# A change to a kernel

A Trainium2 kernel in raw Bass. Each change is traced through the code before it is run; then its result is given, and at the end why.

## The inputs

From the reference program:

~~~python
kernel_name = 'mk_cond_seq_d4_seqx_r4_dba1d1'
~~~

The reference program's inputs, by name, type and shape:

~~~text
x: float32 [16, 256, 256]
cond_1024: float32 [16, 256]
L0_cond_ln_g: float32 [256]
L0_cond_ln_b: float32 [256]
L0_cond_W1: float32 [256, 256]
L0_cond_b1: float32 [256]
L0_cond_W2: float32 [256, 8192]
L0_cond_b2: float32 [8192]
L1_cond_adaln_mamba_w: float32 [256, 768]
L1_cond_adaln_mamba_b: float32 [768]
L1_cond_adaln_mlp_w: float32 [256, 768]
L1_cond_adaln_mlp_b: float32 [768]
L1_cond_mlp_w1: float32 [256, 512]
L1_cond_mlp_w2: float32 [256, 512]
L1_cond_mlp_w3: float32 [512, 256]
L1_cond_fwd_in_w: float32 [256, 1024]
L1_cond_fwd_xproj_w: float32 [512, 640]
L1_cond_fwd_dt_bias: float32 [512]
L1_cond_fwd_A_log: float32 [512, 64]
L1_cond_fwd_D: float32 [512]
L1_cond_fwd_out_w: float32 [512, 256]
L1_cond_bwd_in_w: float32 [256, 1024]
L1_cond_bwd_xproj_w: float32 [512, 640]
L1_cond_bwd_dt_bias: float32 [512]
L1_cond_bwd_A_log: float32 [512, 64]
L1_cond_bwd_D: float32 [512]
L1_cond_bwd_out_w: float32 [512, 256]
L2_cond_W_mod: float32 [256, 1536]
L2_cond_b_mod: float32 [1536]
L2_cond_W_qkv: float32 [256, 3072]
L2_cond_W_out: float32 [1024, 256]
L2_cond_b_out: float32 [256]
L2_cond_W1: float32 [256, 1024]
L2_cond_b1: float32 [1024]
L2_cond_W2: float32 [1024, 256]
L2_cond_b2: float32 [256]
L3_cond_Wqkv: float32 [256, 768]
L3_cond_bqkv: float32 [768]
L3_cond_Wproj: float32 [256, 256]
L3_cond_bproj: float32 [256]
L3_cond_W1: float32 [256, 1024]
L3_cond_b1: float32 [1024]
L3_cond_W2: float32 [1024, 256]
L3_cond_b2: float32 [256]
L3_cond_Wt: float32 [256, 1536]
L3_cond_bt: float32 [1536]
L3_cond_g1: float32 [256]
L3_cond_be1: float32 [256]
L3_cond_g2: float32 [256]
L3_cond_be2: float32 [256]
~~~

## The kernel

This version passes the check below. Parts that the changes do not touch are left out, as marked.

~~~python
import numpy as np
from contextlib import ExitStack
import concourse.bass as bass
from concourse import mybir
F32 = mybir.dt.float32
BF16 = mybir.dt.bfloat16
ALU = mybir.AluOpType
ACT = mybir.ActivationFunctionType
AX = mybir.AxisListType
P = 128
NB, T, D = 16, 256, 256
PAIR = 2
UNITS = NB // PAIR
# ... lines 14 to 19 left out
PARTS = 3
ROWS = PARTS * PARTS * PAIR
TC = T // P
TS = 64
Q = 4
QR = P // Q
EPS = 1e-5
H = 16
# ... lines 28 to 30 left out
VEC = {}
def _columns():
    at = 0
# ... lines 34 to 42 left out
MOD = {n: 2 * k for k, n in enumerate(
# ... lines 44 to 47 left out
def wait(eng, sem, value):
    if isinstance(value, int) and value <= 0:
        return
    eng.wait_ge(sem, value)
# ... lines 52 to 54 left out
def over_units(eng, body, count=UNITS):
# ... lines 56 to 58 left out
def conditioning(nc, ctx, io, keep, scratch):
    sems = []
    with ExitStack() as c:
        def sb(name, shape, dt=F32):
            return c.enter_context(nc.sbuf_tensor(name, shape, dt))
        def sem(name):
            sems.append(nc.alloc_semaphore(name="c_" + name))
            return sems[-1]
# ... lines 67 to 89 left out
        small_in, w1_in, w2_in, wm_in, a_in = (sem(n) for n in ("small_in", "w1_in", "w2_in", "wm_in", "a_in"))
# ... lines 91 to 94 left out
        bb_out, a_out, exp_done, az_zero, split_v, split_a, one_done, fold, eps_set = (
            sem(n) for n in ("bbout", "aout", "exp", "azz", "splitv", "splita", "one", "fold", "eps"))
        with nc.Block() as block:
            @block.sync
            def _(sp):
# ... lines 100 to 104 left out
                at = 0
# ... lines 106 to 190 left out
            def _(dve):
# ... lines 192 to 241 left out
                for m in range(8):
                    dve.wait_ge(bb_mm, m + 1)
                    dve.tensor_tensor(wbb[:, m * 512:(m + 1) * 512], pw[0:NB, 1 + m % 3, :],
                                      b2b[:, m * 512:(m + 1) * 512], ALU.add).then_inc(bb_done, 1)
    release(nc, sems)
def prepare(nc, ctx, io, keep, scratch):
    sems = []
    with ExitStack() as c:
        def sb(name, shape, dt=F32):
            return c.enter_context(nc.sbuf_tensor("p_" + name, shape, dt))
        def sem(name):
            sems.append(nc.alloc_semaphore(name="p_" + name))
            return sems[-1]
        vec, mod, wa = keep["vec"], keep["mod"], keep["wa"]
        ones = sb("ones", [P, P])
        ident = sb("ident", [P, P])
# ... lines 258 to 288 left out
        s = {n: sem(n) for n in names}
        with nc.Block() as block:
            @block.sync
            def _(sp):
# ... lines 293 to 303 left out
                def unit(i, last=False):
                    wait(sp, s["x1_done"], i + 1)
                    sp.dma_start(scratch["X1"][i], x1[:]).then_inc(s["x1_out"], 16)
                    if not last:
                        load(i + 1)
                    for r in range(2):
                        k = 2 * i + r
                        wait(sp, s["sz_done"], k + 1)
                        sp.dma_start(scratch["SZ"][r, i], sz[:]).then_inc(s["sz_out"], 16)
                        wait(sp, s["skip_done"], IC * k + IC)
                        sp.dma_start(scratch["SK"][r, i], skip[:]).then_inc(s["skip_out"], 16)
                        wait(sp, s["cs_done"], 2 * k + 2)
                        sp.dma_start(scratch["C2"][r, i], cs[:]).then_inc(s["cs_out"], 16)
# ... lines 317 to 336 left out
                sp.wait_ge(s["x1_out"], 16 * UNITS)
                for n in ("sz_out", "skip_out", "cs_out"):
                    sp.wait_ge(s[n], 32 * UNITS)
                sp.wait_ge(s["bz_out"], 32 * PARTS * PARTS * UNITS)
                for n in ("dp_out", "up_out"):
                    sp.wait_ge(s[n], 32 * IC * UNITS)
            @block.gpsimd
            def _(pool):
                pool.memset(ident[:], 0.0).then_inc(s["z1"], 1)
                pool.wait_ge(s["z1"], 1)
                pool.affine_select(out=ident[:], in_=ident[:], compare_op=ALU.not_equal, fill=1.0, base=0,
                                   pattern=[[-1, P]], channel_multiplier=1).then_inc(s["const"], 1)
                def unit(i):
                    for r in range(2):
# ... lines 351 to 354 left out
                        pool.tensor_tensor(u[:], dt_[:], xs[:], ALU.mult).then_inc(s["u_done"], 1)
                over_units(pool, unit)
            @block.tensor
            def _(pe):
                pe.wait_ge(s["w_in"], 16 * 8)
                pe.wait_ge(s["const"], 2)
# ... lines 361 to 447 left out
            def _(act):
                def unit(i):
                    wait(act, s["low1_mm"], i + 1)
                    act.copy(low[:, 0, :], g0[0:RANK, 0, :]).then_inc(s["low1_done"], 1)
# ... lines 452 to 454 left out
                    act.copy(low[:, 1, :], g0[0:RANK, 1, :]).then_inc(s["low2_done"], 1)
# ... lines 456 to 461 left out
                    act.activation(rstd[:], rstd[:], ACT.Exp, scale=-0.5).then_inc(s["rstd_done"], 1)
# ... lines 463 to 472 left out
                    def softplus(n):
# ... lines 474 to 478 left out
                        act.activation(sp_[:], sp_[:], ACT.Exp, scale=-1.0).then_inc(s["soft_e"], 1)
                        wait(act, s["soft_e"], n + 1)
                        act.activation(sp_[:], sp_[:], ACT.Ln, bias=1.0).then_inc(s["soft_done"], 1)
                    def parts_b(n):
# ... lines 483 to 486 left out
                        for b in range(PAIR):
                            act.copy(bz[:, 0, 2 * b:2 * b + 2, b, :],
# ... lines 489 to 491 left out
                        for b in range(PAIR):
                            act.copy(bz[:, 1, 2 * b:2 * b + 2, b, :], bres[:, 2 * b:2 * b + 2, :]).then_inc(s["bz1"], 1)
                    def parts_dt(n):
                        wait(act, s["dt_done"], n + 1)
                        wait(act, s["dp_out"], 16 * IC * n)
                        act.copy(dp[:, :, 0, :], dt_[:]).then_inc(s["dp0"], 1)
                        wait(act, s["dres"], n + 1)
                        act.copy(dp[:, :, 1, :], pre[:]).then_inc(s["dp1"], 1)
                    def parts_u(n):
                        wait(act, s["ut_mm"], n + 1)
                        wait(act, s["up_out"], 16 * IC * n)
                        act.copy(up[:, 0], g1[:]).then_inc(s["up0"], 1)
                        wait(act, s["ures"], n + 1)
                        act.copy(up[:, 1], sp_[:]).then_inc(s["up1"], 1)
# ... lines 506 to 519 left out
            def _(dve):
                dve.memset(ones[:], 1.0 / D).then_inc(s["const"], 1)
# ... lines 522 to 524 left out
                def unit(i):
# ... lines 526 to 533 left out
                    dve.tensor_tensor(x1[:], x[:], g1[:, 2:4, :], ALU.add).then_inc(s["x1_done"], 1)
                    wait(dve, s["mean_mm"], i + 1)
                    wait(dve, s["x1_done"], i + 1)
                    dve.tensor_tensor(xc[:], x1[:], g0[:, 2, None, :].to_broadcast([P, FC, N]),
                                      ALU.subtract).then_inc(s["xc_done"], 1)
                    wait(dve, s["rstd_done"], i + 1)
                    dve.tensor_tensor(xc[:], xc[:], rstd[:, None, :].to_broadcast([P, FC, N]),
                                      ALU.mult).then_inc(s["xn_done"], 1)
# ... lines 542 to 544 left out
                    for k in range(FC):
                        for b in range(PAIR):
                            dve.tensor_scalar(h[0][:, k, b * T:(b + 1) * T], xc[:, k, b * T:(b + 1) * T],
                                              keep["mb"][:, b, MOD["m_sc"] + k:MOD["m_sc"] + k + 1],
                                              keep["mb"][:, b, MOD["m_sh"] + k:MOD["m_sh"] + k + 1],
                                              ALU.mult, ALU.add).then_inc(s["h_done"], 1)
# ... lines 551 to 553 left out
                    def before_softplus(n, r):
# ... lines 555 to 558 left out
                        for m in range(IC):
                            dve.tensor_scalar(pre[:, m, :], g0[:, m, :], vec[:, db + m:db + m + 1], None,
                                              ALU.add).then_inc(s["pre_done"], 1)
                    def skipped(n, r):
# ... lines 563 to 565 left out
                        for m in range(IC):
                            dve.scalar_tensor_tensor(skip[:, m, :], xs[:, m, :], vec[:, d0 + m:d0 + m + 1],
                                                     sz[:, m, :], ALU.mult, ALU.mult).then_inc(s["skip_done"], 1)
                    def to_dt(n):
# ... lines 570 to 573 left out
                        dve.scalar_tensor_tensor(dt_[:], pre[:], 0.0, sp_[:], ALU.max, ALU.add).then_inc(s["dt_done"], 1)
# ... lines 575 to 603 left out
                        wait(dve, s["dt_done"], n + 1)
                        dve.tensor_tensor(sp_[:], g1[:], up[:, 0], ALU.subtract).then_inc(s["ures"], 1)
                        wait(dve, s["up1"], n + 1)
                        wait(dve, s["ures"], n + 1)
                        dve.tensor_tensor(up[:, 2], sp_[:], up[:, 1], ALU.subtract).then_inc(s["up2"], 1)
                    before_softplus(2 * i, 0)
                    skipped(2 * i, 0)
                    to_dt(2 * i)
                    b_and_c(2 * i)
                    remainders_dt(2 * i)
                    remainders_u(2 * i)
                    before_softplus(2 * i + 1, 1)
                    to_dt(2 * i + 1)
                    remainders_dt(2 * i + 1)
                    skipped(2 * i + 1, 1)
                    b_and_c(2 * i + 1)
                    remainders_u(2 * i + 1)
                over_units(dve, unit)
    release(nc, sems)
def scan(nc, ctx, io, keep, scratch):
    TB = TS
# ... lines 625 to 638 stand in the diff
            return c.enter_context(nc.sbuf_tensor("s_" + name, shape, dt))
# ... lines 640 to 888 stand in the diff
            @block.vector
            def _(dve):
# ... lines 891 to 925 stand in the diff
        self.start = start or {"mm": 0, "v": 0, "a": 0}
        self.names = [n for n, _, _ in jobs]
        self.reader = [e for _, e, _ in jobs]
        self.ring, self.base, self.count = ring, base, len(jobs)
        assert self.count % ring == 0
        self.per = {e: sum(n for _, r, n in jobs if r == e) for e in "va"}
        self.upto = [sum(n for _, r, n in jobs[:k + 1] if r == e) for k, (_, e, _) in enumerate(jobs)]
    def bank(self, name):
        return self.base + self.names.index(name) % self.ring
    def made(self, i, name):
        return self.start["mm"] + i * self.count + self.names.index(name) + 1
    def taken(self, i, name):
        k = self.names.index(name)
        return self.start[self.reader[k]] + i * self.per[self.reader[k]] + self.upto[k]
    def before(self, i, name):
        k = self.names.index(name) - self.ring
        at = i if k >= 0 else i - 1
        return self.reader[k], self.start[self.reader[k]] + at * self.per[self.reader[k]] + self.upto[k]
def finish_scan(nc, ctx, io, keep, scratch):
    sems = []
    with ExitStack() as c:
        def sb(name, shape, dt=F32):
            return c.enter_context(nc.sbuf_tensor("f_" + name, shape, dt))
        def sem(name):
            sems.append(nc.alloc_semaphore(name="f_" + name))
            return sems[-1]
# ... lines 952 to 965 left out
        ps = c.enter_context(nc.psum_tensor("f_ps", [P, 8, 512], F32))
# ... lines 967 to 969 left out
        s = {n: sem(n) for n in ("w_in ones x_in y_in0 y_in1 vec_b mul0 mul1 yg0 yg1 mm taken_v taken_a "
                                 "sq_done ln_done rstd_done xn_done h_done x_out").split()}
        def bank_free(pe, i, name):
            e, value = jobs.before(i, name)
            wait(pe, s["taken_" + e], value)
        with nc.Block() as block:
            @block.sync
            def _(sp):
# ... lines 978 to 981 left out
                def unit(i):
                    for r in range(2):
                        wait(sp, s[f"yg{r}"], i)
                        for m in range(IC):
                            sp.dma_start(y[r][:, m, :].rearrange("p (b t) -> p b t", b=PAIR), scratch["Y"][r, m, i]
                                         ).then_inc(s[f"y_in{r}"], 16)
                        sp.dma_start(sz[r][:], scratch["SZ"][r, i]).then_inc(s[f"y_in{r}"], 16)
                        sp.dma_start(skip[r][:], scratch["SK"][r, i]).then_inc(s[f"y_in{r}"], 16)
                    wait(sp, s["taken_v"], jobs.taken(i - 1, "po1"))
                    sp.dma_start(x[:], scratch["X1"][i]).then_inc(s["x_in"], 16)
# ... lines 992 to 994 left out
                    sp.dma_start(scratch["X2"][bass.ds(i - 1, 1)].rearrange("o p c n -> (o p) c n"), xo[:]
                                 ).then_inc(s["x_out"], 16)
                over_units(sp, unit)
                sp.wait_ge(s["taken_v"], jobs.taken(UNITS - 1, "out1"))
                sp.dma_start(scratch["X2"][UNITS - 1], xo[:]).then_inc(s["x_out"], 16)
                sp.wait_ge(s["x_out"], 16 * UNITS)
            @block.tensor
            def _(pe):
                pe.wait_ge(s["w_in"], 80)
                pe.wait_ge(s["ones"], 1)
                def unit(i):
                    for m in range(FC):
                        bank_free(pe, i, f"po{m}")
                        for r in range(2):
                            wait(pe, s[f"yg{r}"], i + 1)
                            for k in range(IC):
                                mm = pe.matmul(ps[:, jobs.bank(f"po{m}"), :], ow[:, r, k, m * P:(m + 1) * P],
# ... lines 1012 to 1015 left out
                    for k in range(FC):
                        mm = pe.matmul(ps[:, jobs.bank("mean"), :], ones[:], x2[:, k, :], start=(k == 0), stop=(k == FC - 1))
# ... lines 1018 to 1020 left out
                    for k in range(FC):
                        mm = pe.matmul(ps[:, jobs.bank("var"), :], ones[:], sq[:, k, :], start=(k == 0), stop=(k == FC - 1))
                    mm.then_inc(s["mm"], 1)
                    wait(pe, s["h_done"], 4 * i + 4)
                    for m in range(HC):
                        for name, w in ((f"g{m}", w1), (f"l{m}", w2)):
                            bank_free(pe, i, name)
                            for k in range(FC):
                                mm = pe.matmul(ps[:, jobs.bank(name), :], w[:, k, m * P:(m + 1) * P], h[:, k, :],
# ... lines 1030 to 1032 left out
                    for m in range(FC):
                        bank_free(pe, i, f"out{m}")
                        for k in range(HC):
                            mm = pe.matmul(ps[:, jobs.bank(f"out{m}"), :], w3[:, k, m * P:(m + 1) * P], prod[:, k, :],
# ... lines 1037 to 1040 left out
            def _(act):
                def unit(i):
# ... lines 1043 to 1046 left out
                    act.activation(rstd[:], ps[:, jobs.bank("var"), :], ACT.Ln, bias=keep["eps"][:]
                                   ).then_inc(s["taken_a"], 1)
                    wait(act, s["taken_a"], jobs.taken(i, "var"))
                    act.activation(rstd[:], rstd[:], ACT.Exp, scale=-0.5).then_inc(s["rstd_done"], 1)
                    for m in range(HC):
                        wait(act, s["mm"], jobs.made(i, f"g{m}"))
                        act.activation(gate[:, m, :], ps[:, jobs.bank(f"g{m}"), :], ACT.Silu).then_inc(s["taken_a"], 1)
                over_units(act, unit)
            @block.vector
            def _(dve):
                dve.memset(ones[:], 1.0 / D).then_inc(s["ones"], 1)
                def unit(i):
# ... lines 1059 to 1061 left out
                    for r in range(2):
                        wait(dve, s[f"y_in{r}"], 16 * (IC + 2) * (i + 1))
                        dve.tensor_tensor(y[r][:], y[r][:], sz[r][:], ALU.mult).then_inc(s[f"mul{r}"], 1)
# ... lines 1065 to 1067 left out
                        dve.tensor_tensor(out[:, :, ::-1] if r else out, y[r][:].rearrange("p c (b t) -> p (c b) t", t=T),
                                          skip[r][:].rearrange("p c (b t) -> p (c b) t", t=T), ALU.add
# ... lines 1070 to 1072 left out
                    for m in range(FC):
                        wait(dve, s["mm"], jobs.made(i, f"po{m}"))
                        for b in range(PAIR):
                            cols = slice(b * T, (b + 1) * T)
                            ch = MOD["m_g"] + m
                            dve.scalar_tensor_tensor(x2[:, m, cols], ps[:, jobs.bank(f"po{m}"), cols],
                                                     mb[:, b, ch:ch + 1], x[:, m, cols], ALU.mult, ALU.add
# ... lines 1080 to 1082 left out
                    dve.tensor_tensor(xc[:], x2[:], ps[:, jobs.bank("mean"), None, :].to_broadcast([P, FC, N]),
                                      ALU.subtract).then_inc(s["taken_v"], 1)
                    wait(dve, s["rstd_done"], i + 1)
                    dve.tensor_tensor(xc[:], xc[:], rstd[:, None, :].to_broadcast([P, FC, N]), ALU.mult
                                      ).then_inc(s["xn_done"], 1)
                    wait(dve, s["xn_done"], i + 1)
                    for m in range(FC):
                        for b in range(PAIR):
                            cols = slice(b * T, (b + 1) * T)
                            sc, sh = MOD["p_sc"] + m, MOD["p_sh"] + m
                            dve.tensor_scalar(h[:, m, cols], xc[:, m, cols], mb[:, b, sc:sc + 1], mb[:, b, sh:sh + 1],
                                              ALU.mult, ALU.add).then_inc(s["h_done"], 1)
# ... lines 1095 to 1100 left out
                    for m in range(FC):
                        wait(dve, s["mm"], jobs.made(i, f"out{m}"))
                        for b in range(PAIR):
                            cols = slice(b * T, (b + 1) * T)
                            ch = MOD["p_g"] + m
# ... lines 1106 to 1110 left out
def transformer(nc, ctx, io, keep, scratch, layer, x_from, x_to):
    HR, dh = (DH2, DH2) if layer == 2 else (PADH, DH3)
    HT = P // HR
# ... lines 1114 to 1120 left out
    RING = 4
    NORM, TURN, PV = 2, 3, 4
    sems = []
    with ExitStack() as c:
        def sb(name, shape, dt=F32):
            return c.enter_context(nc.sbuf_tensor(f"t{layer}_" + name, shape, dt))
        def sem(name):
            sems.append(nc.alloc_semaphore(name=f"t{layer}_" + name))
            return sems[-1]
# ... lines 1130 to 1134 left out
        ones, ident = sb("ones", [P, P]), sb("ident", [P, P])
# ... lines 1136 to 1156 left out
        s = {n: sem(n) for n in ("w_in ones ident zero x_in vec_b vec_n mm taken_v taken_a sq ln rstd xn h s_mm max exp recip "
# ... lines 1158 to 1162 left out
        before = {"mean1": (7, 1), "var1": (6, 2)}
        def bank(name, i=0):
# ... lines 1165 to 1169 left out
        with nc.Block() as block:
            @block.sync
            def _(sp):
# ... lines 1173 to 1175 left out
                def unit(i):
                    wait(sp, s["x2_done"], 2 * i + 2)
                    sp.dma_start(x[:], x_from[(i + 1) % UNITS]).then_inc(s["x_in"], 16)
# ... lines 1179 to 1181 left out
                sp.wait_ge(s["x_in"], 16 * (UNITS + 1))
                sp.wait_ge(s["x_out"], 16 * UNITS)
            @block.gpsimd
            def _(pool):
                pool.memset(ident[:], 0.0).then_inc(s["ident"], 1)
                pool.wait_ge(s["ident"], 1)
                pool.affine_select(out=ident[:], in_=ident[:], compare_op=ALU.not_equal, fill=1.0, base=0,
                                   pattern=[[-1, P]], channel_multiplier=1).then_inc(s["ident"], 1)
            @block.tensor
            def _(pe):
# ... lines 1192 to 1197 left out
                def scores(i, n):
                    wait(pe, s["exp"], i * HEADS + n - 1)
                    b, tile, lo = n // H, (n % H) // HT, HR * (n % HT)
# ... lines 1201 to 1208 left out
                def turn(i, n):
                    wait(pe, s["norm"], i * HEADS + n + 1)
                    wait(pe, s["pt"], i * HEADS + n - 1)
# ... lines 1212 to 1216 left out
                def values(i, n):
                    wait(pe, s["pt"], i * HEADS + n + 1)
                    b, tile, lo = n // H, n // HT, HR * (n % HT)
# ... lines 1220 to 1228 left out
                pe.wait_ge(s["ident"], 2)
# ... lines 1230 to 1275 left out
            def _(act):
                def norm(i, g):
# ... lines 1278 to 1282 left out
                    act.activation(rstd[:], bank(var, i), ACT.Ln, bias=keep["eps"][:]).then_inc(s["taken_a"], 1)
                    wait(act, s["taken_a"], taken(i, var))
                    act.activation(rstd[:], rstd[:], ACT.Exp, scale=-0.5).then_inc(s["rstd"], 1)
                norm(BEFORE, 1)
                def unit(i):
                    for t in range(N // P):
                        for m in range(VB):
                            wait(act, s["mm"], jobs.made(i, f"v{t}_{m}"))
                            act.copy(vt[:, t, m * 512:(m + 1) * 512], bank(f"v{t}_{m}")).then_inc(s["taken_a"], 1)
                    for n in range(HEADS + TURN):
                        if n < HEADS:
                            at = n % RING
                            wait(act, s["max"], i * HEADS + n + 1)
                            wait(act, s["t_mm"], i * HEADS + n + 1 - RING)
# ... lines 1297 to 1314 left out
            def _(dve):
# ... lines 1316 to 1333 left out
                def residual(i, g, what, m, bias, dst, source, done):
                    wait(dve, s["mm"], jobs.made(i, f"{what}{m}"))
                    wait(dve, s[done], 2 * i + m)
                    for b in range(PAIR):
                        cols = slice(b * T, (b + 1) * T)
                        ch = MOD[steps[g][2] + "_g"] + m
# ... lines 1340 to 1353 left out
                def unit(i):
# ... lines 1355 to 1361 left out
                    for w, dst in (("q", qf), ("k", kf)):
                        for m in range(MT):
# ... lines 1364 to 1366 left out
                            at = VEC[f"b{w}3"][0] + m
                            if layer == 3 and w == "q":
                                for g in range(HT):
                                    lo, hi = HR * g, HR * (g + 1)
# ... lines 1371 to 1378 left out
                    for n in range(HEADS + PV + 1):
                        if NORM <= n < HEADS + NORM:
                            m = n - NORM
                            wait(dve, s["exp"], i * HEADS + m + 1)
                            at = m % RING
# ... lines 1384 to 1395 left out
                        if 0 <= m < HEADS and m % HT == HT - 1:
# ... lines 1397 to 1401 left out
                            if layer == 3:
                                at = VEC["bv3"][0] + col
# ... lines 1404 to 1426 left out
def program(nc, io, out):
# ... lines 1428 to 1434 left out
    scratch = {
# ... lines 1436 to 1447 left out
    with ExitStack() as ctx:
        def sb(name, shape, dt=F32):
            return ctx.enter_context(nc.sbuf_tensor(name, shape, dt))
# ... lines 1451 to 1512 left out
~~~

## The check

Each version is built for the chip and then run in the instruction-level simulator with its race detector on. The run must end, and the outputs must be finite and agree with the reference within bounds. A version can fail by a data race, a semaphore race, a deadlock, NaN or inf, wrong values, a read of memory that it has not written, or a refusal by the build. The simulator fills memory that was never written with NaN and refuses most reads of bytes that still belong to an earlier tile.

## Change 1, to the kernel above

~~~diff
--- before.py
+++ after.py
@@ -625,14 +625,14 @@
     NT = T // TB
     FG = 1024 // TB
     STEPS = P // FG
-    HALVES = TB // 4
     TQ = TB // Q
-    RING = 8
+    RING = 6
+    HB = 3
     SEQS = 2 * IC * UNITS
     W = TB + 1
-    LAG = 3
-    AHEAD = LAG - 1
+    BEHIND = 6
     ROW = P + PAIR
+    LROWS = TB // 4
     sems = []
     with ExitStack() as c:
         def sb(name, shape, dt=F32):
@@ -640,249 +640,250 @@
         def sem(name):
             sems.append(nc.alloc_semaphore(name="s_" + name))
             return sems[-1]
-        hb = [sb(f"h{e}", [P, P, W]) for e in range(2)]
+        hb = [sb(f"h{e}", [P, P, W]) for e in range(HB)]
         decay = [sb(f"decay{e}", [P, FG, W]) for e in range(RING)]
         dl = [sb(f"dl{e}", [P, QR, TB], BF16) for e in range(2)]
         ul = [sb(f"ul{e}", [P, TQ, P], BF16) for e in range(2)]
-        al = sb("al", [P, P, P], BF16)
-        bl = sb("bl", [P, TB, P], BF16)
+        al = [sb(f"al{e}", [P, QR, P], BF16) for e in range(HB)]
+        bl = [sb(f"bl{e}", [P, TQ, P], BF16) for e in range(2)]
         cl = [sb(f"cl{e}", [P, TB, PAIR]) for e in range(2)]
-        cz = sb("cz", [P, TB // 4 * ROW])
+        cz = [sb(f"cz{e}", [P, LROWS * ROW]) for e in range(2)]
         ytok = sb("ytok", [P, P])
         ys = [sb(f"ys{e}", [P, PAIR, TB]) for e in range(2)]
         ident = sb("ident", [P, P])
         one = sb("one", [P, 1])
         zcol = sb("zcol", [P, P])
         pa = [c.enter_context(nc.psum_tensor(f"s_pa{e}", [P, FG, TB], F32)) for e in range(2)]
-        pb = [c.enter_context(nc.psum_tensor(f"s_pb{e}", [P, 4, P], F32)) for e in range(2)]
-        py = c.enter_context(nc.psum_tensor("s_py", [P, 512], F32))
-        pt = c.enter_context(nc.psum_tensor("s_pt", [P, 512], F32))
+        pb = c.enter_context(nc.psum_tensor("s_pb", [P, 2, 4, P], F32))
+        py = [c.enter_context(nc.psum_tensor(f"s_py{e}", [P, 512], F32)) for e in range(2)]
         dt_in = [sem(f"dt_in{e}") for e in range(2)]
         u_in = [sem(f"u_in{e}") for e in range(2)]
-        a_in = [sem(f"a_in{q}") for q in range(Q)]
-        b_in = [sem(f"b_in{q}") for q in range(Q)]
+        b_in = [sem(f"b_in{e}") for e in range(2)]
+        a_in = sem("a_in")
         c_in = [sem(f"c_in{e}") for e in range(2)]
         y_out = [sem(f"y_out{e}") for e in range(2)]
         zeroed, adt_mm, exp_done, scanned, bu_mm, bu_done, carried, c_filled, y_mm, ytok_done, yt_mm, y_done, const = (
             sem(n) for n in ("zeroed", "adt_mm", "exp_done", "scanned", "bu_mm", "bu_done", "carried",
                              "c_filled", "y_mm", "ytok_done", "yt_mm", "y_done", "const"))
-        ZEROED = 1 + RING + 6
+        ZEROED = 1 + RING + 1
+        CONST = 4
         def sequences(eng, body):
-            body(0, True, False)
-            with eng.Fori(1, SEQS - 1) as n:
-                body(n, False, False)
-            body(SEQS - 1, False, True)
+            body(0, True, False, 0)
+            with eng.Fori(0, (SEQS - 1) // HB - 1) as g:
+                for q in range(HB):
+                    body(HB * g + (1 + q), False, False, (1 + q) % HB)
+            for q in range(HB):
+                body(SEQS - HB + q, False, q == HB - 1, (1 + q) % HB)
         def ahead(n, e, m):
             return n + (e + m) // NT, (e + m) % NT
-        def before(n, e):
-            return (n, e - 2) if e >= 2 else (n - 1, e + NT - 2)
         def uses(n, e):
             return NT // 2 * n + e // 2 + 1
+        def group(j, bank):
+            return 2 * (j % 2) + bank
+        def times(h, bank):
+            return TQ * group(h, bank) + 4 * (h // 2)
         with nc.Block() as block:
             @block.sync
             def _(sp):
                 def of_unit(n):
                     return (n // (IC * UNITS)) * UNITS + n % UNITS
-                def rows(tile, q, lo, hi):
-                    return tile[QR * q:QR * q + ROWS, lo:hi, :].rearrange("r a b -> r (a b)")
+                def rows(tile, q):
+                    return tile[QR * q:QR * q + ROWS, :, :].rearrange("r a b -> r (a b)")
                 def moving(source):
                     s = source.rearrange("j b a f -> (j b) (a f)")
                     return s[None].to_broadcast([PARTS, PARTS * PAIR, s.shape[1]])
                 def load_dt(n, e):
                     for q in range(Q):
-                        sp.dma_start(rows(dl[e % 2], q, 0, QR), moving(scratch["D3f"][n, :, :, e, QR * q:QR * q + QR, :])
+                        sp.dma_start(rows(dl[e % 2], q), moving(scratch["D3f"][n, :, :, e, QR * q:QR * q + QR, :])
                                      ).then_inc(dt_in[e % 2], 16)
                 def load_u(n, e):
                     for q in range(Q):
                         t = e * TB % P + TQ * q
-                        sp.dma_start(rows(ul[e % 2], q, 0, TQ),
-                                     moving(scratch["U3f"][n, :, :, e * TB // P, t:t + TQ, :])
+                        sp.dma_start(rows(ul[e % 2], q), moving(scratch["U3f"][n, :, :, e * TB // P, t:t + TQ, :])
                                      ).then_inc(u_in[e % 2], 16)
-                def load_b(n, e, q):
-                    t = e * TB % P + TQ * q
-                    sp.dma_start(rows(bl, q, TQ * q, TQ * q + TQ),
-                                 scratch["B3f"][of_unit(n), :, :, :, e * TB // P, t:t + TQ, :].rearrange(
-                                     "i j b t f -> (i j b) (t f)")).then_inc(b_in[q], 16)
-                def load_a(n, q):
-                    sp.dma_start(rows(al, q, QR * q, QR * q + QR),
-                                 scratch["A3"][n // UNITS, :, :, :, QR * q:QR * q + QR, :].rearrange(
-                                     "i j b d f -> (i j b) (d f)")).then_inc(a_in[q], 16)
+                def load_b(n, e):
+                    for q in range(Q):
+                        t = e * TB % P + TQ * q
+                        sp.dma_start(rows(bl[e % 2], q),
+                                     scratch["B3f"][of_unit(n), :, :, :, e * TB // P, t:t + TQ, :].rearrange(
+                                         "i j b t f -> (i j b) (t f)")).then_inc(b_in[e % 2], 16)
+                def load_a(n, z):
+                    for q in range(Q):
+                        sp.dma_start(rows(al[z], q),
+                                     scratch["A3"][n // UNITS, :, :, :, QR * q:QR * q + QR, :].rearrange(
+                                         "i j b d f -> (i j b) (d f)")).then_inc(a_in, 16)
                 def load_c(n, e):
                     sp.dma_start(cl[e % 2][:], scratch["C2f"][of_unit(n), :, e * TB:(e + 1) * TB, :]
                                  ).then_inc(c_in[e % 2], 16)
                 def store_y(n, e):
                     wait(sp, y_done, NT * n + e + 1)
                     sp.dma_start(scratch["Yf"][n, :, :, e * TB:(e + 1) * TB], ys[e % 2][:]).then_inc(y_out[e % 2], 16)
-                sp.wait_ge(zeroed, ZEROED)
-                for q in range(Q):
-                    load_a(0, q)
-                    load_b(0, 0, q)
+                load_a(0, 0)
                 for e in range(2):
+                    load_b(0, e)
+                    load_u(0, e)
                     load_dt(0, e)
-                    load_u(0, e)
                     load_c(0, e)
-                for q in range(Q):
-                    sp.wait_ge(bu_mm, 4 * q + 4)
-                    load_b(0, 1, q)
-                load_u(0, 2)
-                def sequence(n, first, last):
+                def sequence(n, first, last, z):
                     for e in range(NT):
                         k = NT * n + e
-                        if e == NT - 1 and not last:
-                            for q in range(Q):
-                                wait(sp, adt_mm, STEPS * k + 2 * q + 2)
-                                load_a(n + 1, q)
+                        if e == 0 and not last:
+                            wait(sp, adt_mm, STEPS * (k - NT))
+                            load_a(n + 1, (z + 1) % HB)
                         if not (last and e + 2 >= NT):
-                            for q in range(Q):
-                                wait(sp, bu_mm, HALVES * (k + 1) + 4 * q + 4)
-                                load_b(*ahead(n, e, 2), q)
-                            if not (last and e + 3 >= NT):
-                                load_u(*ahead(n, e, 3))
+                            wait(sp, bu_mm, STEPS * (k + 1))
+                            load_b(*ahead(n, e, 2))
+                            load_u(*ahead(n, e, 2))
+                        if not (first and e < 3):
+                            store_y(*ahead(n, e, -3))
+                        if not (last and e + 2 >= NT):
                             wait(sp, adt_mm, STEPS * k + STEPS)
                             load_dt(*ahead(n, e, 2))
-                        if not (first and e < 2):
-                            store_y(*before(n, e))
-                        if last:
-                            wait(sp, c_filled, 2 * k)
-                        if not (first and e == 0) and not (last and e + 1 >= NT):
-                            load_c(*ahead(n, e, 1))
+                            wait(sp, c_filled, k + 1)
+                            load_c(*ahead(n, e, 2))
                 sequences(sp, sequence)
-                for e in range(2):
-                    store_y(SEQS - 1, NT - 2 + e)
+                for e in range(1, NT):
+                    store_y(SEQS - 1, e)
                 for e in range(2):
                     sp.wait_ge(y_out[e], 16 * SEQS * NT // 2)
             @block.tensor
             def _(pe):
-                def adt(n, e, j):
+                def adt(n, e, z, j):
                     if j == 0:
                         wait(pe, dt_in[e % 2], 64 * uses(n, e))
-                    if j % 2 == 0:
-                        wait(pe, a_in[j // 2], 16 * (n + 1))
+                        if e == 0:
+                            wait(pe, a_in, 64 * (n + 1))
                     wait(pe, exp_done, STEPS * (NT * n + e) + j - 1)
-                    for m in range(FG):
-                        d = FG * j + m
-                        mm = pe.matmul(pa[j % 2][:, m, :], al[:, d, :], dl[e % 2][:, d % QR, :], start=True, stop=True)
+                    for i in range(FG // 2):
+                        for bank in range(2):
+                            r, d = QR * group(j, bank), FG // 2 * (j // 2) + i
+                            mm = pe.matmul(pa[j % 2][:, FG // 2 * bank + i, :], al[z][r:r + ROWS, d, :],
+                                           dl[e % 2][r:r + ROWS, d, :], start=True, stop=True)
                     mm.then_inc(adt_mm, 1)
                 def bu(n, e, h):
                     k = NT * n + e
                     if h == 0:
                         wait(pe, u_in[e % 2], 64 * uses(n, e))
-                    if h % 4 == 0:
-                        wait(pe, b_in[h // 4], 16 * (k + 1))
-                    wait(pe, bu_done, HALVES * k + h - 1)
-                    for m in range(4):
-                        t = 4 * h + m
-                        mm = pe.matmul(pb[h % 2][:, m, :], bl[:, t, :], ul[e % 2][:, t % TQ, :], start=True, stop=True)
+                        wait(pe, b_in[e % 2], 64 * uses(n, e))
+                    wait(pe, bu_done, STEPS * k + h)
+                    for i in range(4):
+                        for bank in range(2):
+                            r, t = QR * group(h, bank), 4 * (h // 2) + i
+                            moved = ul[e % 2][r:r + ROWS, t, :].rearrange("r (q a i) -> r a q i", q=Q, a=Q)
+                            mm = pe.matmul(pb[:, bank, i, :], bl[e % 2][r:r + ROWS, t, :], moved, start=True, stop=True)
                     mm.then_inc(bu_mm, 1)
-                def ch(k, e, j):
-                    if j == 0:
+                def ch(k, e, at, h):
+                    if h == 0:
                         wait(pe, scanned, STEPS * (k + 1))
-                        wait(pe, ytok_done, k)
-                    if j % 4 == 0:
-                        wait(pe, c_filled, 2 * k + j // 4 + 1)
-                    for m in range(8):
-                        t = 8 * j + m
-                        row, q = t // 4, t % 4
-                        mm = pe.matmul(py[QR * q:QR * q + QR, 0:P], cz[:, row * P + QR * q:row * P + QR * q + QR],
-                                       hb[e % 2][:, :, 1 + t], start=(row == 0), stop=(row == TB // 4 - 1))
+                        wait(pe, c_filled, k + 1)
+                        wait(pe, y_done, k - 1)
+                    for bank in range(2):
+                        l = times(h, bank) // 4
+                        for q in range(4):
+                            states = hb[at][:, :, 1 + 4 * l + q].rearrange("p (a q i) -> p q a i", a=Q, q=Q)
+                            mm = pe.matmul(py[e % 2][QR * q:QR * q + QR, 0:P],
+                                           cz[e % 2][:, l * P + QR * q:l * P + QR * q + QR],
+                                           states, start=(l == 0), stop=(l == LROWS - 1))
                     mm.then_inc(y_mm, 1)
-                def turn_y(k):
+                def turn_y(k, e):
                     wait(pe, ytok_done, k + 1)
-                    wait(pe, y_done, k)
-                    pe.transpose(pt[:, 0:P], ytok[:], ident[:]).then_inc(yt_mm, 1)
-                pe.wait_ge(const, 3)
+                    pe.transpose(py[e % 2][:, P:2 * P], ytok[:], ident[:]).then_inc(yt_mm, 1)
+                pe.wait_ge(const, CONST)
                 pe.wait_ge(zeroed, ZEROED)
-                adt(0, 0, 0)
-                adt(0, 0, 1)
-                for h in range(HALVES):
+                adt(0, 0, 0, 0)
+                adt(0, 0, 0, 1)
+                for h in range(STEPS):
                     bu(0, 0, h)
-                def sequence(n, first, last):
+                def sequence(n, first, last, z):
                     for e in range(NT):
                         k = NT * n + e
                         more = not (last and e == NT - 1)
                         for j in range(STEPS):
+                            if more:
+                                bu(*ahead(n, e, 1), j)
                             if j + 2 < STEPS:
-                                adt(n, e, j + 2)
+                                adt(n, e, z, j + 2)
                             elif more:
-                                adt(*ahead(n, e, 1), j + 2 - STEPS)
-                            if j == LAG + 1 and not (first and e < 2):
-                                turn_y(k - 2)
-                            m = j - AHEAD
-                            if m < 0:
+                                to, at = ahead(n, e, 1)
+                                adt(to, at, z if at else (z + 1) % HB, j + 2 - STEPS)
+                            if j == 1 and not (first and e < 3):
+                                turn_y(k - 3, (e + 1) % 2)
+                            if j < BEHIND:
                                 if not (first and e < 2):
-                                    ch(k - 2, e, m + STEPS)
-                                if not (first and e == 0):
-                                    bu(n, e, 2 * (m + STEPS))
-                                    bu(n, e, 2 * (m + STEPS) + 1)
-                            else:
-                                if not (first and e == 0):
-                                    ch(k - 1, e + 1, m)
-                                if more:
-                                    bu(*ahead(n, e, 1), 2 * m)
-                                    bu(*ahead(n, e, 1), 2 * m + 1)
+                                    ch(k - 2, e, (z + e - 2) % HB, j - BEHIND + STEPS)
+                            elif not (first and e < 1):
+                                ch(k - 1, e + 1, (z + e - 1) % HB, j - BEHIND)
                 sequences(pe, sequence)
-                final = NT * SEQS - 1
-                for j in range(STEPS - AHEAD, STEPS):
-                    ch(final - 1, 0, j)
-                turn_y(final - 1)
+                final, z = NT * SEQS - 1, (SEQS - 1) % HB + NT - 1
+                turn_y(final - 2, 1)
+                for j in range(STEPS - BEHIND, STEPS):
+                    ch(final - 1, 0, (z - 1) % HB, j)
+                turn_y(final - 1, 0)
                 for j in range(STEPS):
-                    ch(final, 1, j)
-                turn_y(final)
+                    ch(final, 1, z % HB, j)
+                turn_y(final, 1)
             @block.scalar
             def _(act):
-                def take_bu(n, e, h):
+                def take_bu(n, e, at, h):
                     k = NT * n + e
-                    wait(act, bu_mm, HALVES * k + h + 1)
-                    wait(act, y_mm, STEPS * (k - 2) + h // 2 + 1)
-                    act.copy(hb[e % 2][:, :, 1 + 4 * h:5 + 4 * h], pb[h % 2][:].rearrange("p t d -> p d t")
-                             ).then_inc(bu_done, 1)
-                def take_y(k):
+                    wait(act, bu_mm, STEPS * k + h + 1)
+                    wait(act, y_mm, STEPS * (k - HB) + h + 1)
+                    out = hb[at][:, :, 1:W].rearrange("p d (g a i) -> p d g a i", g=Q, i=4)[
+                        :, :, 2 * (h % 2):2 * (h % 2) + 2, h // 2, :]
+                    act.copy(out, pb[:].rearrange("p b t d -> p d b t")).then_inc(bu_done, 1)
+                def take_y(k, e):
                     wait(act, y_mm, STEPS * (k + 1))
                     wait(act, yt_mm, k)
-                    act.copy(ytok[:], py[:, 0:P]).then_inc(ytok_done, 1)
+                    act.copy(ytok[:], py[e % 2][:, 0:P]).then_inc(ytok_done, 1)
+                def turned_y(k, n, e):
+                    wait(act, yt_mm, k + 1)
+                    wait(act, y_out[e % 2], 16 * (uses(n, e) - 1))
+                    act.copy(ys[e % 2][:].rearrange("p b (l q) -> p b l q", q=4),
+                             py[e % 2][:, P:2 * P].rearrange("p (q l b) -> p b l q", q=4, b=PAIR)).then_inc(y_done, 1)
                 act.wait_ge(zeroed, ZEROED)
-                for h in range(HALVES):
-                    take_bu(0, 0, h)
-                def sequence(n, first, last):
+                for h in range(STEPS):
+                    take_bu(0, 0, 0, h)
+                def sequence(n, first, last, z):
                     for e in range(NT):
                         k = NT * n + e
                         for j in range(STEPS):
-                            if j == LAG - 1 and not (first and e < 2):
-                                take_y(k - 2)
+                            if j == BEHIND and not (first and e < 2):
+                                take_y(k - 2, e)
+                            if j == 3 and not (first and e < 3):
+                                turned_y(k - 3, *ahead(n, e, -3))
                             wait(act, adt_mm, STEPS * k + j + 1)
                             wait(act, scanned, STEPS * k + j + 1 - RING)
-                            act.activation(decay[j % RING][:, :, 1:W], pa[j % 2][:], ACT.Exp).then_inc(exp_done, 1)
-                            m = j - LAG
-                            if m < 0:
-                                if not (first and e == 0):
-                                    take_bu(n, e, 2 * (m + STEPS))
-                                    take_bu(n, e, 2 * (m + STEPS) + 1)
-                            elif not (last and e == NT - 1):
-                                take_bu(*ahead(n, e, 1), 2 * m)
-                                take_bu(*ahead(n, e, 1), 2 * m + 1)
+                            act.activation(decay[(STEPS * e + 2 * z + j) % RING][:, :, 1:W], pa[j % 2][:], ACT.Exp
+                                           ).then_inc(exp_done, 1)
+                            if not (last and e == NT - 1):
+                                take_bu(*ahead(n, e, 1), (z + e + 1) % HB, j)
                 sequences(act, sequence)
-                for e in range(2):
-                    take_y(NT * SEQS - 2 + e)
+                final = NT * SEQS - 1
+                turned_y(final - 2, SEQS - 1, 1)
+                take_y(final - 1, 0)
+                turned_y(final - 1, SEQS - 1, 2)
+                take_y(final, 1)
+                turned_y(final, SEQS - 1, 3)
             @block.gpsimd
             def _(pool):
-                pool.memset(cz[:], 0.0).then_inc(const, 1)
+                for e in range(2):
+                    pool.memset(cz[e][:], 0.0).then_inc(const, 1)
                 pool.memset(one[:], 1.0).then_inc(const, 1)
                 pool.memset(ident[:], 0.0).then_inc(zeroed, 1)
                 pool.wait_ge(zeroed, ZEROED)
                 pool.affine_select(out=ident[:], in_=ident[:], compare_op=ALU.not_equal, fill=1.0, base=0,
                                    pattern=[[-1, P]], channel_multiplier=1).then_inc(const, 1)
-                pool.wait_ge(const, 3)
+                pool.wait_ge(const, CONST)
                 def fill(n, e):
                     k = NT * n + e
                     wait(pool, c_in[e % 2], 16 * uses(n, e))
-                    for g in range(2):
-                        wait(pool, y_mm, STEPS * (k - 1) + 4 * g + 4)
-                        out = cz[:].rearrange("p (l m) -> p l m", m=ROW)[:, 8 * g:8 * g + 8, 0:P].rearrange(
-                            "p l (q m) -> p l q m", m=QR)[:, :, :, 0:PAIR]
-                        pool.tensor_tensor(out, cl[e % 2][:, 32 * g:32 * g + 32, :].rearrange("p (l q) b -> p l q b", q=4),
-                                           one[:, None, None, 0:1].to_broadcast([P, 8, 4, PAIR]), ALU.mult
-                                           ).then_inc(c_filled, 1)
-                def sequence(n, first, last):
+                    wait(pool, y_mm, STEPS * (k - 1))
+                    out = cz[e % 2][:].rearrange("p (l m) -> p l m", m=ROW)[:, :, 0:P].rearrange(
+                        "p l (q m) -> p l q m", m=QR)[:, :, :, 0:PAIR]
+                    pool.tensor_tensor(out, cl[e % 2][:].rearrange("p (l q) b -> p l q b", q=4),
+                                       one[:, None, None, 0:1].to_broadcast([P, LROWS, 4, PAIR]), ALU.mult
+                                       ).then_inc(c_filled, 1)
+                def sequence(n, first, last, z):
                     for e in range(NT):
                         fill(n, e)
                 sequences(pool, sequence)
@@ -891,35 +892,22 @@
                 for e in range(RING):
                     dve.memset(decay[e][:, :, 0], 0.0).then_inc(zeroed, 1)
                 dve.memset(zcol[:], 0.0).then_inc(zeroed, 1)
-                dve.memset(al[:], 0.0)
-                dve.memset(bl[:], 0.0).then_inc(zeroed, 1)
-                for e in range(2):
-                    dve.memset(dl[e][:], 0.0).then_inc(zeroed, 1)
-                    dve.memset(ul[e][:], 0.0).then_inc(zeroed, 1)
                 dve.wait_ge(zeroed, ZEROED)
-                def turned_y(k, n, e):
-                    wait(dve, yt_mm, k + 1)
-                    wait(dve, y_out[e % 2], 16 * (uses(n, e) - 1))
-                    dve.tensor_copy(ys[e % 2][:].rearrange("p b (l q) -> p b l q", q=4),
-                                    pt[:, 0:P].rearrange("p (q l b) -> p b l q", q=4, b=PAIR)).then_inc(y_done, 1)
-                def sequence(n, first, last):
+                def sequence(n, first, last, z):
                     for e in range(NT):
                         k = NT * n + e
-                        wait(dve, bu_done, HALVES * (k + 1))
+                        to, before = (z + e) % HB, (z + e - 1) % HB
+                        wait(dve, bu_done, STEPS * (k + 1))
                         wait(dve, scanned, STEPS * k)
-                        start = hb[(e + 1) % 2][:, :, TB] if e else zcol[:]
-                        dve.tensor_copy(hb[e % 2][:, :, 0], start).then_inc(carried, 1)
+                        start = hb[before][:, :, TB] if e else zcol[:]
+                        dve.tensor_copy(hb[to][:, :, 0], start).then_inc(carried, 1)
                         wait(dve, carried, k + 1)
                         for j in range(STEPS):
                             wait(dve, exp_done, STEPS * k + j + 1)
-                            seg = hb[e % 2][:, FG * j:FG * j + FG, :].rearrange("p d w -> p (d w)")
-                            dve.tensor_tensor_scan(seg, decay[j % RING][:].rearrange("p d w -> p (d w)"), seg,
-                                                   0.0, ALU.mult, ALU.add).then_inc(scanned, 1)
-                            if j == LAG + 1 and not (first and e < 2):
-                                turned_y(k - 2, *before(n, e))
+                            seg = hb[to][:, FG * j:FG * j + FG, :].rearrange("p d w -> p (d w)")
+                            dve.tensor_tensor_scan(seg, decay[(STEPS * e + 2 * z + j) % RING][:].rearrange("p d w -> p (d w)"),
+                                                   seg, 0.0, ALU.mult, ALU.add).then_inc(scanned, 1)
                 sequences(dve, sequence)
-                for e in range(2):
-                    turned_y(NT * SEQS - 2 + e, SEQS - 1, NT - 2 + e)
     release(nc, sems)
 class Jobs:
     def __init__(self, jobs, ring, base=0, start=None):
~~~

### Trace

1. Hunks in order.
 - Constants: RING 8→6, HB=3, BEHIND=6, LROWS=16; LAG and HALVES go.
 - Buffers: hb ×3, decay ×6, al ×3 packed as [P,32,128], bl ×2, cz ×2; pb becomes one 2-bank tensor, py ×2, pt goes.
 - Semaphores: a_in becomes one semaphore, b_in one per parity; ZEROED and CONST change.
 - sequences(): the loop is unrolled by 3 and passes z.
 - sync: load and store order. tensor: 18-row matmuls, new step order. scalar: strided take_bu, turned_y arrives from vector. gpsimd: a single fill per tile. vector: memsets and turned_y go.

2. Indices, taking IC=4, so SEQS=64; IC's own line is left out. `eng.Fori(0, (SEQS - 1) // HB - 1)` gives g=0..19 and n=1..60, then 61, 62, 63. z is n%3 throughout (61→1, 63→0). With k=4n+e, `(z + e) % HB` is k%3. The decay slot is (8e+2z+j)%6, and (32n+8e+j)%6 equals it because 32n≡2n mod 6. Sound.

3. Space. SBUF bytes: hb 99840, decay 24960, dl 8192, ul 8192, al 24576, bl 8192, cl 1024, cz 16640, ytok 512, ys 1024, ident 512, zcol 512, one padded to 32: 194208, against 177312 before. The size of `keep` is left out, so the total cannot be formed; about 18 KiB under 208 KiB remains for it. PSUM: pa 4 banks, pb 2, py 2, which is exactly 8.

4. Do the 18-row matmuls read unwritten rows now that the memsets are gone? `rows` loads partitions 32q..32q+17, and the operands are `al[z][r:r+ROWS, d, :]` and `dl[e % 2][r:r+ROWS, d, :]` with r=0, 32, 64 or 96. Only loaded rows are read, and the starts are legal row tiles.

5. Can two row tiles write one PSUM bank at once? In adt, pa[0] takes groups 0 and 1, pa[1] groups 2 and 3; each group has its own 2 KiB bank. In bu, bank 0 sees group 0 at h=0 and group 2 at h=1, but `wait(pe, bu_done, STEPS * k + h)` holds h=1 until the copy of h=0 has finished. Closed.

6. Channel order. adt stores d=32·group+8a+i at 32a+8·group+i. bu permutes the moving operand as `r (q a i) -> r a q i`, the same order. ch undoes it with `p (a q i) -> p q a i`. Times: group 2(h%2)+bank with offset 4(h//2)+i; take_bu's g, a, i selection writes exactly those. ch's l=4·group+h//2 starts at 0 (h=0, bank 0) and ends at 15 (h=7, bank 1), so start and stop stand first and last. Values agree.

7. Does the transpose clear an open accumulation in py? At k, j=1, turn_y(k-3) goes to py[(e+1)%2], while ch(k-2) accumulates in py[e%2]. ch(k-1) starts at j=6 in the first bank and waits for y_done≥k-2, which covers tile k-3. The tail uses 253→1, 254→0, 255→1. Closed.

8. hb reuse. take_bu(k+1,h) overwrites tile k-2 after `wait(act, y_mm, STEPS * (k - HB) + h + 1)`, in which k stands for the tile being filled. ch(k-2,h) reads the same times and waits for all its scans. The carry read of column 64 for tile k-1 precedes scan(k,0); ACT at j=7 has waited for scanned≥8k+2. Closed.

9. Deadlock. take_bu(k+1,j) needs ch(k-2,j), which PE issued two steps earlier. turned_y(k-3) at ACT (k,3) needs PE (k,1), which needs take_y(k-3) at ACT (k-1,6), which needs ch(k-3,7) at PE (k-1,5). SP's store_y(k-3) precedes load_dt(k+2), which is not needed before PE (k+1,6). No cycle.

10. Initialisation counts: zeroed gets ident 1 + decay 6 + zcol 1 = 8 = ZEROED. const gets cz 2 + one 1 + affine_select 1 = 4 = CONST. fill waits for ch of tile k-2 before it rewrites cz[e%2], and load_c waits for c_filled. Closed.

11. Load semaphores by parity: dt_in, u_in and b_in get four DMAs of 16, and PE waits for 64·uses. The next load of a parity follows adt_mm or bu_mm of the tile that consumed the previous one, so each wait's increments come from one generation. Closed.

12. Does a_in keep that property? load_a puts four DMAs, 64 in all, on the one `a_in`. SP begins with `load_a(0, 0)`, issues b, u, dt and c loads without any wait, then enters sequence(0), where e==0 runs `wait(sp, adt_mm, STEPS * (k - NT))`. With k=0 the value is -32, and `wait` returns for an integer ≤0. `load_a(n + 1, (z + 1) % HB)` therefore issues load_a(1,1) while load_a(0,0) may still be in flight: eight DMAs on one semaphore.

13. PE's first adt does `wait(pe, a_in, 64 * (n + 1))`, that is ≥64. Can load_a(1) supply part of the 64? The count is 128 once both land, and nothing holds the second four back until the first four are seen. The Trainium skill's DMA page says two DMAs in flight sharing a semaphore can satisfy a threshold early, and asks for one semaphore per in-flight slot. al has three slots but one count. The bytes go to different buffers, so SP's guard protects the slot, not the meaning of the count.

14. Does issue on one queue save it? The same page says completion is not FIFO per issuing engine. Strongly ordered semaphore writes order each SDMA engine separately; engines finish independently, so one engine's early increments for a(1) can stand in for another's late ones for a(0). The other waits before adt(0) are zeroed, const and dt_in[0], none of which counts a(0).

15. Middle trip: n=10. SP issues load_a(11) after adt_mm≥288, sequence 8's adt being complete. Sequence 9's last tile also made SP wait for adt_mm≥320. Neither requires adt(10,0,0) to have passed its a_in≥704. Last trip: n=62 issues load_a(63); n=63 issues none. The old code issued load_a(n+1,q) only after `adt_mm` showed that quarter consumed.

16. Weighing: the arithmetic, bank use, slot reuse and step order close. The a_in threshold does not: increments of two generations can meet the very first wait, on every schedule, because no wait lies between the two loads. A detector that looks at who can meet a wait should report that semaphore before any data race on al[0]. What could defeat the forecast is a model that treats the SP queue as completing in order; unseen `keep` space is a smaller doubt. Forecast: a semaphore race on a_in.

Verdict before the run: it fails with a semaphore race (chance of passing: 17 in 100).

### Result

The version failed with a semaphore race.

~~~text
SemaphoreRace: SP (I-1668) increments semaphore 106:s_a_in from 64 to 80 and is not ordered after PE (I-2872)'s wait for it >= 64, which can be met by SP (I-1638) (incremented it to 16), SP (I-1639) (incremented it to 32), SP (I-1640) (incremented it to 48), SP (I-1641) (incremented it to 64) and also by SP (I-1639) (incremented it to 32), SP (I-1640) (incremented it to 48), SP (I-1641) (incremented it to 64) and this update: on hardware the wait may pass after either.
~~~

## Trying a fix

Steps 12 to 14 found it: I-1638 to I-1641 are `load_a(0, 0)`, I-1668 is the first DMA of `load_a(1, 1)`, and I-2872 waits for 64 on `a_in`. SP must see generation n complete before issuing n+1; this also covers step 15's middle trips without dividing by three.

~~~diff
--- before.py
+++ after.py
@@ -730,4 +730,5 @@
                         if e == 0 and not last:
                             wait(sp, adt_mm, STEPS * (k - NT))
+                            wait(sp, a_in, 64 * (n + 1))
                             load_a(n + 1, (z + 1) % HB)
                         if not (last and e + 2 >= NT):
~~~

Before `load_a(n + 1, ...)`, SP has seen all 64 * (n + 1) increments, so each new one is ordered after those counted by PE's wait. The DMAs awaited are already issued and need no later SP work, so no cycle arises. No count, buffer or semaphore is added. The parity semaphores recount cleanly. What remains is a fault hidden behind the first; the failed version, with the same buffers, already built and reached the race report. Chance of passing: 88 in 100.

The patched version passed the check.

The run confirms that the added wait removes the report and that no second fault shows in the simulator; the patched version was not run on a chip. It cures the fault: every load of n+1 follows all 64 * (n + 1) increments. Given up is the overlap of `load_a(0, 0)` with `load_a(1, 1)`. One semaphore per `al` slot, with a count per slot, would be another place to mend.

## Why change 1 failed

The deciding rule, from the Trainium skill's DMA page, is that DMAs in flight on one semaphore can fill a count early. The replaced kernel had one semaphore per quarter and waited for `STEPS * k + 2 * q + 2` before `load_a(n + 1, q)`, which put each load after PE's wait for the one before. On a chip PE could multiply rows of `al[0]` that have not landed (not run).

The trace in hindsight. Steps 12 to 14 decided it: the skipped −32 wait, eight DMAs on one count, and no completion order from a shared queue. Recounted, 288, 320 and 704 in step 15 hold, and so do the decay slots.

The patched version settles step 3's open doubt about the size of `keep`, since it allocates the same buffers and builds. It also supports the closings on banks, channel order and deadlock as far as the simulator shows. Steps 2 and 3 rested on left-out lines for IC and `keep`. That neither wait named in step 15 gives the order in the middle trip is sound from the code, but the message shows only the first trip.

To carry over. When buffers become a ring but their loads share one counting semaphore, check that the next generation's loads are issued only after the current one's increments have all been waited for, or after the consumer has passed its wait for them. In a ring of several slots, a guard that only protects the slot need not give that order, whether it is skipped as on the first trip or waited on as in the middle.
